# A change to a kernel

A Trainium2 kernel in raw Bass. Each change is traced through the code before it is run; then its result is given, and at the end why.

## The inputs

From the reference program:

~~~python
kernel_name = 'mk_sandwich_d1_jaxref_r8_bdc7f3'
_drawn_inputs = setup_inputs
def setup_inputs(seed: int=0):
    np.random.seed(seed)
    _w = jnp.asarray
    def _L0_attn_setup():
        import jax, jax.numpy as jnp
        import numpy as np
        B, T, C = (64, 32, 128)
        N_HEAD, HEAD_SIZE, KV_RANK = (16, 64, 128)
        BLOCK_SIZE = 32
        key = jax.random.key(seed)
        ks = jax.random.split(key, 5)
        HD = N_HEAD * HEAD_SIZE
        def init(k, shape):
            fan_in = shape[0]
            bound = 1.0 / np.sqrt(fan_in)
            return jax.random.uniform(k, shape, jnp.float32, -bound, bound)
        return {'x': jax.random.normal(ks[0], (B, T, C), jnp.float32), 'w_kv_down': init(ks[1], (C, KV_RANK)), 'w_kv_up': init(ks[2], (KV_RANK, 2 * HD)), 'w_q': init(ks[3], (C, HD)), 'w_out': init(ks[4], (HD, C))}
    _L0_attn_in = _L0_attn_setup()
    def _L0_ffn_setup():
        import jax, jax.numpy as jnp
        import numpy as np
        B, S, D, F, E = (1, 128, 128, 512, 8)
        EPS = 1e-05
        def _sublayer(xs, g, b, W1e, b1e, W2e, b2e):
            mu = jnp.mean(xs, axis=-1, keepdims=True)
            var = jnp.mean(jnp.square(xs - mu), axis=-1, keepdims=True)
            h = (xs - mu) * jax.lax.rsqrt(var + EPS) * g + b
            return xs + jax.nn.relu(h @ W1e.T + b1e) @ W2e.T + b2e
        key = jax.random.key(seed)
        ks = jax.random.split(key, 4)
        x = jax.random.normal(ks[0], (B, S, D), jnp.float32)
        centroids = jax.random.normal(ks[1], (E, D), jnp.float32) * 0.1
        gamma = jnp.ones((E, D), jnp.float32)
        beta = jnp.zeros((E, D), jnp.float32)
        W1 = jax.random.normal(ks[2], (E, F, D), jnp.float32) * 0.02
        b1 = jnp.zeros((E, F), jnp.float32)
        W2 = jax.random.normal(ks[3], (E, D, F), jnp.float32) * 0.02
        b2 = jnp.zeros((E, D), jnp.float32)
        return {'x': x, 'centroids': centroids, 'gamma': gamma, 'beta': beta, 'W1': W1, 'b1': b1, 'W2': W2, 'b2': b2}
    _L0_ffn_in = _L0_ffn_setup()
    _d = {'L0_attn_x': _L0_attn_in['x'], 'L0_attn_w_kv_down': _L0_attn_in['w_kv_down'], 'L0_attn_w_kv_up': _L0_attn_in['w_kv_up'], 'L0_attn_w_q': _L0_attn_in['w_q'], 'L0_attn_w_out': _L0_attn_in['w_out'], 'L0_ffn_centroids': _L0_ffn_in['centroids'], 'L0_ffn_gamma': _L0_ffn_in['gamma'], 'L0_ffn_beta': _L0_ffn_in['beta'], 'L0_ffn_W1': _L0_ffn_in['W1'], 'L0_ffn_b1': _L0_ffn_in['b1'], 'L0_ffn_W2': _L0_ffn_in['W2'], 'L0_ffn_b2': _L0_ffn_in['b2']}
    _x0 = _d['L0_attn_x']
    _d['L0_attn_x'] = jax.random.normal(jax.random.fold_in(jax.random.key(seed), 1), (32, 256, 128), dtype=_x0.dtype)
    del _x0
    return _d
def setup_inputs(seed=0):
    import zlib
    import numpy as np
    out = dict(_drawn_inputs(seed))
    spreads = {'L0_ffn_gamma': (1.0, 0.6),
     'L0_ffn_beta': (0.0, 2.0),
     'L0_ffn_b1': (0.0, 0.755),
     'L0_ffn_b2': (0.0, 0.1)}
    factors = {}
    for name, (base, spread) in spreads.items():
        noise = np.random.default_rng([zlib.crc32(name.encode()), seed]).standard_normal(out[name].shape)
        drawn = base * np.exp(spread * noise) if base else spread * noise
        out[name] = jnp.asarray(drawn.astype(out[name].dtype))
    for name, factor in factors.items():
        out[name] = (out[name] * factor).astype(out[name].dtype)
    return out
~~~

## The kernel

This version passes the check below. Parts that the changes do not touch are left out, as marked.

~~~python
# ... lines 1 to 3 stand in the diff
ALU = mybir.AluOpType
ACT = mybir.ActivationFunctionType
AX = mybir.AxisListType
F32 = mybir.dt.float32
F32R = mybir.dt.float32r
BF16 = mybir.dt.bfloat16
U32 = mybir.dt.uint32
I32 = mybir.dt.int32
P = 128
# ... lines 13 to 16 left out
C_EPS = 257
# ... lines 18 to 21 left out
def block_kernel(nc, x, wd_t, wup, wq_t, wo, cent_t, gamma_t, beta_t, ffn_w, out):
    ntok, C = x.shape
    T = 256
    NB = ntok // T
    HD = wup.shape[1] // 2
    D = 64
    NH = HD // D
    E = cent_t.shape[1]
    FB = ffn_w.shape[2] // (2 * P)
    PAIRS = NH // 2
    SLOTS = 2 * PAIRS
    ITERS = NB // 2
    PAD = 2 * T
    REGION = ntok + T
    TILES = ntok // T + E - 1
    assert C == P and PAIRS == 8 and NB % 2 == 0 and ITERS >= 2
    rows = nc.dram_tensor("routed_rows", [E * REGION + T, ROW], F32, kind="Internal").ap()
    with ExitStack() as ctx:
        def sb(name, shape, dt=F32):
            return ctx.enter_context(nc.sbuf_tensor(name, shape, dt))
# ... lines 42 to 45 left out
        psT = ps("psT", [P, 2, T])
# ... lines 47 to 57 left out
        def by_half(buf, b):
            return buf[:, b].rearrange("p h (k e c) -> p e (h k) c", k=3, e=2)
        qk_hi = sb("qk_hi", [P, PAIRS, 2, P], F32R)
        qk_lo = sb("qk_lo", [P, PAIRS, 2, P], F32R)
        b_hi = sb("b_hi", [P, NH, P], F32R)
        b_lo = sb("b_lo", [P, NH, P], F32R)
# ... lines 64 to 71 stand in the diff
        onesb = sb("onesb", [P, P], BF16)
        neg_half = sb("neg_half", [P, 2])
# ... lines 74 to 113 left out
        best = sb("best", [P, 2])
        ea = sb("ea", [P, 2])
# ... lines 116 to 121 left out
        base = sb("base", [P, 2, E])
        dsel = sb("dsel", [P, 2, E])
        dst = sb("dst", [P, 2, 2], U32)
        idf = sb("idf", [P, 2, 2])
        two_t = sb("two_t", [P, 2])
# ... lines 127 to 136 stand in the diff
            st3_done mv3_done r3_steps f_ready f_tr ft_ready scored argmax_steps onehot_ready ranked dest_steps
            dest_ready rows_written row_done nn_stored exp_done alpha_steps gain_steps gain_ready"""
        S = {n: sem(n) for n in names.split()}
        FU = 8
        EARLY = 2 * FU
        DRAIN = 6
        regb = sb("regb", [P, E])
# ... lines 144 to 148 left out
        csum = sb("csum", [P, 3, E])
        cntd = sb("cntd", [P, E])
        cntdi = sb("cntdi", [P, 2, E], I32)
        full = sb("full", [P, E])
        cfull = sb("cfull", [P, 3, E])
# ... lines 154 to 156 left out
        left = sb("left", [P, E])
# ... lines 158 to 162 left out
        texp = sb("texp", [P, TILES])
        tpre = sb("tpre", [P, TILES])
        trow = sb("trow", [P, 3, TILES])
        table = sb("table", [P, TILES, 2], I32)
        fin = softmax[:].rearrange("p a k -> p (a k)")[:, 0:FU * 2 * ROW].rearrange("p (f t c) -> p f t c", f=FU, t=2)
        gg, on = xin, xres
# ... lines 169 to 189 stand in the diff
        stored = [sem(f"stored{i}") for i in range(FU)]
        psH = psS[:].rearrange("p b (j t) -> p (b j) t", j=2)
        psN, psY, psO = psP[:, 0, :], psT, psZ
# ... lines 193 to 213 stand in the diff
                row = eng.value_load(ends[0:1, e:e + 1], min_val=0, max_val=(e + 1) * REGION - PAD)
                eng.dma_start(rows[bass.ds(row, PAD), :].rearrange("(t p) c -> p t c", p=P),
# ... lines 216 to 221 stand in the diff
                if live(FU):
# ... lines 223 to 233 stand in the diff
                        drain(n)
                if k == EARLY - 1:
                    sp.wait_ge(S["rows_written"], 16 + 32 * NB)
                    sp.wait_ge(S["pad_stored"], 16 * E)
            ffn_phases(sp, slot, behind)
        def ffn_pe(pe, drain):
            mm = nc.tensor.matmul
# ... lines 241 to 250 stand in the diff
                        last = nc.tensor.transpose(psN[:, t * P:(t + 1) * P], fin[:, s, t, 0:P], ident[:])
                    last.then_inc(S["n_tr"], 1)
                if live(1):
                    pe.wait_ge(S["nt_ready"], m0 + s)
                    pe.wait_ge(S["w1st_ready"], m0 + s)
                    if live(2):
                        pe.wait_ge(S["relu_a"], m0 + s - 1)
                        pe.wait_ge(S["relu_d"], m0 + s - 1)
# ... lines 259 to 265 stand in the diff
                    pe.wait_ge(S["yt_ready"], m0 + s - 2)
                    if live(4):
                        pe.wait_ge(S["g_steps"], 2 * (m0 + s - 3) - 1)
                    for t in range(2):
                        last = nc.tensor.transpose(psO[:, t, 0:P], yt[:, t * P:(t + 1) * P], ident[:])
                    last.then_inc(S["y_tr"], 1)
# ... lines 272 to 290 stand in the diff
                if live(0):
# ... lines 292 to 304 stand in the diff
                    for t in range(2):
                        last = nc.scalar.activation(gsd[:, b, t:t + 1], gmv[:, b, t, 1:2], ACT.Sqrt,
                                                    bias=fin[:, sf, t, C_EPS:C_EPS + 1])
# ... lines 308 to 371 stand in the diff
            v = nc.vector
            def late_table(part):
                src = tix[:, 0:TILES - EARLY]
                dst_ = slice(EARLY, TILES)
                wide = [P, TILES - EARLY, E]
# ... lines 377 to 414 stand in the diff
                    dve.wait_ge(S["y_tr"], m + 1)
                    if live(6):
                        dve.wait_ge(S["on_ready"], m - 1)
                    for t in range(2):
                        last = v.scalar_tensor_tensor(gg[:, b, t, :], psO[:, t, 0:P], fin[:, sf, t, C_GAIN:C_GAIN + 1],
                                                      fin[:, sf, t, 0:P], ALU.mult, ALU.add)
                    last.then_inc(S["g_steps"], 1)
                    dve.wait_ge(S["g_steps"], 2 * m + 1)
# ... lines 423 to 441 stand in the diff
                    dve.wait_ge(S["gsd_ready"], m0 + s - 4)
                    v.reciprocal(grs[:, b, :], gsd[:, b, :]).then_inc(S["grs_ready"], 1)
# ... lines 444 to 446 left out
                    elif not live(6):
                        dve.wait_ge(S["x1_ready"], NB)
# ... lines 449 to 453 left out
        def ffn_pool(pool, drain):
            g = nc.gpsimd
            def slot(m0, n0, s, live):
                if live(5):
                    m, b, c, sf = m0 + s - 5, (s - 5) % 2, (s - 5) % 4, (s - 5) % FU
                    pool.wait_ge(S["on_ready"], m + 1)
                    if live(8):
                        pool.wait_ge(stored[s], n0 + n0)
                    g.tensor_tensor(res[:, c], on[:, b], fin[:, sf, :, C_X:C_X + P], ALU.add).then_inc(S["res_ready"], 1)
                    g.tensor_copy(ids[:, c, :], fin[:, sf, :, C_ID].bitcast(U32)).then_inc(S["ids_ready"], 1)
                if live(6):
                    m6, c6 = m0 + s - 6, (s - 6) % 4
                    wait_apart(pool, S["res_ready"], m6 + 1)
                    pool.wait_ge(S["ids_ready"], m6 + 1)
                    for t in range(2):
                        g.indirect_dma_start(out, bass.IndirectOffsetOnAxis(ap=ids[:, c6, t:t + 1], axis=0),
                                             res[:, c6, t, :], None, bounds_check=ntok - 1,
                                             oob_is_err=False).then_inc(stored[(s - 6) % FU], 16)
# ... lines 472 to 476 left out
        def wait_apart(eng, what, value):
            if not isinstance(value, int):
                eng.compute_val(value)
            eng.wait_ge(S["x_loaded"], 16)
            eng.wait_ge(what, value)
# ... lines 482 to 498 left out
        def drain_with(slot):
# ... lines 500 to 505 left out
        def _(sp):
            def load_x(buf, bpar, b, done):
                src = x[bass.ds(b * T, T), :].rearrange("(t p) c -> p t c", p=P)
                sp.dma_start(buf[:, bpar], src).then_inc(done, 16)
            load_x(xin, 0, 0, S["x_loaded"])
# ... lines 511 to 521 stand in the diff
                if r == 0 and live_b(-2):
                    sp.wait_ge(S["xn_ready"], b0 + db + 1)
                    sp.wait_ge(S["x_loaded"], 16 * (b0 + db + 2))
                    load_x(xin, db, b0 + db + 2, S["x_loaded"])
                if r == 3 and live_b(1):
                    if live_b(2):
                        sp.wait_ge(S["x1_ready"], b0 + db - 1)
                    load_x(xres, (db - 1) % 2, b0 + db - 1, S["xr_loaded"])
                if not live(0) and s == 6:
                    pad(sp, range(E))
            phases(sp, slot)
            FFN["sp"](sp, drain_with(slot))
        @block.tensor
        def _(pe):
            mm = nc.tensor.matmul
# ... lines 537 to 571 left out
            def turn_halves(src, done):
                for t in range(2):
                    for e in range(2):
                        half = slice(64 * e, 64 * e + 64)
                        last = nc.tensor.transpose(psPx[:, t, e, :], src[half, t, :], ident[half, half])
                last.then_inc(done, 1)
# ... lines 578 to 589 stand in the diff
                        for e in range(2):
                            h = slice(64 * e, 64 * e + 64)
                            last = mm(psS[:, e, a:z], qq[h, tb, 0, q * P:(q + 1) * P], kk[h, tb, 1, 0:z - a],
# ... lines 593 to 595 left out
            def slot(g0, b0, s, live, live_b):
# ... lines 597 to 607 left out
                if s == B_SLOTS and not live(s + 1):
                    pe.wait_ge(S["b_split"], HD // P)
# ... lines 610 to 668 left out
                if live(6):
                    ub, ur = (s - 6) % 2, (s - 6) % PAIRS
                    pe.wait_ge(S["z_split"], g0 + s - 5)
                    if ur == 0 and live(6 + PAIRS):
                        pe.wait_ge(S["u_copied"], b0 + (s - 6) // PAIRS)
                    for h in range(2):
                        hh = 2 * ur + h
                        for n, (bb, zz) in enumerate(((b_lo, z_hi), (b_hi, z_lo), (b_hi, z_hi))):
                            last = mm(psU[:, 0:T], bb[:, hh, :], zz[:, ub, h, :],
                                      start=(ur == 0 and h == 0 and n == 0),
                                      stop=(ur == PAIRS - 1 and h == 1 and n == 2))
# ... lines 680 to 687 stand in the diff
                if r == 3 and live_b(2) and not live(0):
                    pe.wait_ge(S["f_ready"], b0 + db - 1)
# ... lines 690 to 711 left out
        def _(act):
            cp = lambda o, i: nc.scalar.activation(o, i, ACT.Copy)
# ... lines 714 to 735 left out
            def slot(g0, b0, s, live, live_b):
                r, db = s % PAIRS, s // PAIRS
                def exps(h, lag):
                    pb = (s - lag) % 4
                    act.wait_ge(S["nmax_ready"], 2 * (g0 + s - lag) + 1 + h)
                    for q, (a, z) in enumerate(QCOLS):
                        last = nc.scalar.activation(prob[:, pb, h, a:z], nscore[:, (s - lag) % 2, h, a:z], ACT.Exp,
                                                    bias=nmax[:, pb, h, q:q + 1], scale=-1.0,
# ... lines 744 to 761 left out
                if live(4):
                    act.wait_ge(S["pt_ready"], 2 * (g0 + s - 3))
                    if r == 2 and live_b(-1):
                        act.wait_ge(S["xn_tr"], b0 + db + 2)
                        if live_b(1):
                            act.wait_ge(S["s_ready"], 2 * PAIRS * (b0 + db))
# ... lines 768 to 771 left out
                    if r == 2 and live_b(-1):
                        cp(by_turn(xt_hi[:, (db + 1) % 2, :]), psPx).then_inc(S["xt_hi_done"], 1)
                    if r == 4 and live_b(2):
                        cp(by_turn(ft[:]), psPx).then_inc(S["ft_ready"], 1)
                    cp(by_half(p_hi, s % 2), psPh).then_inc(S["p_hi_done"], 1)
# ... lines 777 to 780 left out
                    matrices_top(2 * s + 1)
                if live(2):
# ... lines 783 to 789 stand in the diff
                    act.wait_ge(S["z_ready"], g0 + s - 4)
# ... lines 791 to 801 stand in the diff
        def _(dve):
            v = nc.vector
            def stats(src, st, st_done):
                for t in range(2):
                    last = v.bn_stats(st[:, t, :], src(t))
# ... lines 807 to 848 left out
            def slot(g0, b0, s, live, live_b):
# ... lines 850 to 869 left out
                if live(4):
                    dve.wait_ge(S["p_hi_done"], g0 + s - 3)
                    v.tensor_tensor(by_half(p_lo, s % 2), psPh, by_half(p_hi, s % 2).bitcast(F32),
                                    ALU.subtract).then_inc(S["p_split"], 1)
                    if s % PAIRS == 2 and live_b(-1):
# ... lines 875 to 877 left out
                        v.tensor_tensor(by_turn(xt_lo[:, par, :]), psPx, by_turn(xt_hi[:, par, :]).bitcast(F32),
                                        ALU.subtract).then_inc(S["x_split"], 1)
# ... lines 880 to 888 left out
                misc_late(g0, b0, s, live, live_b)
                if live(5):
# ... lines 891 to 904 stand in the diff
                    return
                n = b0 + db - 2
                scv = psM[:, 0:2 * E].rearrange("p (t e) -> p t e", t=2)
                dsv = psM[:, 3 * E:5 * E].rearrange("p (t e) -> p t e", t=2)
                first = psM[:, 5 * E:5 * E + 2]
                if r == 5:
                    if k == 0:
                        dve.wait_ge(S["scored"], n + 1)
                        v.tensor_reduce(best[:], scv, AX.X, ALU.max).then_inc(S["argmax_steps"], 1)
                    elif k == 1:
                        dve.wait_ge(S["argmax_steps"], 3 * n + 1)
# ... lines 916 to 918 left out
                        last.then_inc(S["argmax_steps"], 1)
                    elif k == 2:
                        dve.wait_ge(S["argmax_steps"], 3 * n + 2)
                        v.tensor_reduce(first, hitr[:], AX.X, ALU.max).then_inc(S["argmax_steps"], 1)
                    elif k == 3:
                        dve.wait_ge(S["argmax_steps"], 3 * n + 3)
# ... lines 925 to 927 left out
                else:
                    if k == 2:
                        dve.wait_ge(S["ranked"], n + 1)
                        v.tensor_tensor(dsv, scv, base[:, db, :].unsqueeze(1).broadcast_to([P, 2, E]), ALU.add)
                        v.tensor_tensor(base[:, 1 - db, :], psM[:, 2 * E:3 * E], base[:, db, :],
                                        ALU.add).then_inc(S["dest_steps"], 1)
                    elif k == 3:
                        dve.wait_ge(S["dest_steps"], 2 * n + 1)
                        v.tensor_tensor(dsel[:], dsv, oh[:], ALU.mult).then_inc(S["dest_steps"], 1)
                    elif k == 4:
                        dve.wait_ge(S["dest_steps"], 2 * n + 2)
                        v.tensor_reduce(dst[:, db, :], dsel[:], AX.X, ALU.max).then_inc(S["dest_ready"], 1)
                        if db == 0 and not live_b(0):
# ... lines 941 to 951 stand in the diff
                    prep_turned(1, 2)
                if r == 3 and live_b(-2):
                    dve.wait_ge(S["xn_ready"], b0 + db + 2)
                    prep_stats(db, b0 + db + 3)
                if r == 6 and live_b(2):
                    dve.wait_ge(S["exp_done"], b0 + db - 1)
                    v.tensor_scalar(ea1[:], ea[:], 1.0, None, ALU.add).then_inc(S["alpha_steps"], 1)
# ... lines 959 to 983 left out
            FFN["dve"](dve, drain_with(slot))
        @block.gpsimd
        def _(pool):
            g = nc.gpsimd
            def inv_sqrt(dst_, ve, src, mv_done, ve_done, done, n):
                pool.wait_ge(mv_done, n)
                g.tensor_tensor(ve[:], src, eps_t[:], ALU.add).then_inc(ve_done, 1)
                pool.wait_ge(ve_done, n)
                g.tensor_tensor(dst_, ve[:], neg_half[:], ALU.pow).then_inc(done, 1)
            def prep_split(par, n):
# ... lines 994 to 996 left out
                g.tensor_tensor(xk_lo[:, par], xn[:], xk_hi[:, par].bitcast(F32),
                                ALU.subtract).then_inc(S["xk_split"], 1)
            steps = ctx.enter_context(nc.semaphore("const_steps"))
            nst = [0]
            def step(ins):
                nst[0] += 1
                ins.then_inc(steps, 1)
# ... lines 1004 to 1009 stand in the diff
                            channel_multiplier=1).then_inc(S["ident_ready"], 1)
            step(g.memset(mask[:], 0.0))
            for a in (0, T):
                step(g.affine_select(mask[:, a:a + P], mask[:, a:a + P], [[-1, P]], ALU.is_ge, MASKED, base=0,
# ... lines 1014 to 1026 left out
            g.memset(padr[:, :, C_ID:C_ID + 1].bitcast(U32), NOWHERE).then_inc(S["pads_ready"], 1)
# ... lines 1028 to 1047 left out
            def slot(g0, b0, s, live, live_b):
# ... lines 1049 to 1060 left out
                def link(ins):
                    k[0] = k[0] + 1
                    ins.then_inc(S["r3_steps"], 1)
                    pool.wait_ge(S["r3_steps"], k[0])
                if r == 2 and live_b(2):
# ... lines 1066 to 1068 left out
                    g.tensor_tensor(rs3[:], ve3[:], neg_half[:], ALU.pow).then_inc(S["r3_steps"], 1)
# ... lines 1070 to 1072 left out
                if r == 3 and live_b(2):
                    pool.wait_ge(S["rows_written"], 16 + 32 * (b0 + db - 2))
# ... lines 1075 to 1078 left out
                if r == 4 and live_b(2):
                    n = b0 + db - 1
                    wait_apart(pool, S["f_ready"], n)
                    g.tensor_tensor(pay[:, db, :, 0:P], fn[:], rstd2[:].unsqueeze(2).broadcast_to([P, 2, P]),
                                    ALU.mult).then_inc(S["nn_stored"], 1)
                    g.tensor_tensor(sq2[:], rstd2[:], rstd2[:], ALU.mult).then_inc(S["gain_steps"], 1)
                    pool.wait_ge(S["gain_steps"], 2 * n - 1)
                    g.tensor_tensor(pay[:, db, :, C_EPS], sq2[:], eps_t[:], ALU.mult).then_inc(S["gain_steps"], 1)
                if r == 5 and live_b(2):
# ... lines 1088 to 1093 stand in the diff
                    prep_split((db + 1) % 2, b0 + db + 2)
                if r == 6 and live_b(-2):
                    prep_norm(db, b0 + db + 3)
                if r == 6 and live_b(2):
                    n = b0 + db - 1
                    pool.wait_ge(S["alpha_steps"], 2 * n)
                    g.tensor_tensor(pay[:, db, :, C_GAIN], rstd2[:], alpha[:], ALU.mult).then_inc(S["gain_ready"], 1)
                if r == 7 and live_b(2):
                    if not live(0) and db == 1:
                        pool.wait_ge(S["pad_stored"], 16 * E)
                    n = b0 + db - 1
                    wait_apart(pool, S["dest_ready"], n)
# ... lines 1106 to 1109 left out
                    for t in range(2):
                        g.indirect_dma_start(rows, bass.IndirectOffsetOnAxis(ap=dst[:, db, t:t + 1], axis=0),
                                             pay[:, db, t, :], None).then_inc(S["rows_written"], 16)
                if live(2):
                    p2 = (s - 2) % 4
                    pool.wait_ge(S["rinv_ready"], g0 + s - 1)
                    for q, (a, z) in enumerate(((0, P), (P, 384))):
# ... lines 1117 to 1122 stand in the diff
            FFN["pool"](pool, drain_with(slot))
def kernel(L0_attn_x, L0_attn_w_kv_down, L0_attn_w_kv_up, L0_attn_w_q, L0_attn_w_out, L0_ffn_centroids,
           L0_ffn_gamma, L0_ffn_beta, L0_ffn_W1, L0_ffn_b1, L0_ffn_W2, L0_ffn_b2):
    import numpy as np
    import concourse.bacc as bacc
    from concourse.bass_utils import run_bass_kernel_spmd
    shape = L0_attn_x.shape
    C = shape[-1]
    HD = L0_attn_w_q.shape[1]
    E, F, _ = L0_ffn_W1.shape
# ... lines 1133 to 1156 left out
~~~

## The check

Each version is built for the chip and then run in the instruction-level simulator with its race detector on. The run must end, and the outputs must be finite and agree with the reference within bounds. A version can fail by a data race, a semaphore race, a deadlock, NaN or inf, wrong values, a read of memory that it has not written, or a refusal by the build. The simulator fills memory that was never written with NaN and refuses most reads of bytes that still belong to an earlier tile.

## Change 1, to the kernel above

~~~diff
--- before.py
+++ after.py
@@ -1,3 +1,4 @@
+import math
 from contextlib import ExitStack
 import concourse.bass as bass
 from concourse import mybir
@@ -64,8 +65,9 @@
         cent = sb("cent", [P, E])
         gam = sb("gam", [P, E])
         bet = sb("bet", [P, E])
-        wx = sb("wx", [P, E, 2 * FB * P + FB + 1])
-        B1, W2 = FB * P, FB * P + FB
+        w1raw = sb("w1raw", [P, E, FB * P])
+        BETA, B1, W2, B2, RW = 1, 2, 2 + FB, 2 + FB + FB * P, 4 + FB + FB * P
+        wr = sb("wr", [P, E, RW])
         ident = sb("ident", [P, P])
         mask = sb("mask", [P, 384])
         before = sb("before", [P, P], BF16)
@@ -127,10 +129,11 @@
         wd_s = sb("wd_s", [P, P])
         wup_s = sb("wup_s", [P, 2 * HD])
         wq_s = sb("wq_s", [P, HD // P, P])
-        wo_s = sb("wo_s", [P, HD // P, P])
-        v_t = sb("v_t", [P, HD // P, P])
+        wst = sb("wst", [P, 8, RW])
+        wo_s, v_t = (wst[:].rearrange("p n c -> p (n c)")[:, n * HD:(n + 1) * HD].rearrange("p (j c) -> p j c", c=P)
+                     for n in range(2))
         names = """w_loaded q_loaded o_loaded ffnw_loaded ones_ready ident_ready consts_ready k_done k_hi_done q_done q_hi_done qk_split v_done v_copied b_done b_hi_done b_split
-            bias_done bias_added weights_ready
+            vectors_ready
             x_loaded xr_loaded st1_done mv1_done ve1_done rs1_done xn_ready xk_hi_done xn_tr xt_hi_done x_split xk_split
             t_ready t_hi_done t_split s_ready nmax_ready probs_ready rinv_ready norm_ready pt_ready p_hi_done p_split
             z_ready z_hi_done z_split u_done u_copied a_tr st2_done mv2_done ve2_done rs2_done a_norm x1_ready
@@ -169,21 +172,24 @@
         res = wq_s[:].rearrange("p (n t) c -> p n t c", t=2)
         ids = sb("ids", [P, 4, 2], U32)
         nt_hi, nt_lo = xt_hi, xt_lo
-        w1 = sb("w1", [P, E, 2, FB * P], F32R)
+        HF = FB * P // 2
+        w1 = sb("w1", [P, E, 2, 2, HF], F32R)
+        w1_parts = w1[:].rearrange("p e h m f -> p (e h m) f")
+        w1_pieces = w1raw[:].rearrange("p e (k f) -> p (e k) f", f=HF // 2)
+        assert 2 * E == ITERS
         w1st = p_both[:].rearrange("p m b h k -> p (m b h k)")[:, 0:4 * FB * P].rearrange(
-            "p (b m f) -> p b m f", b=2, m=2)
-        W2W = FB + FB * P + 1
-        w2st = sb("w2st", [P, 4, W2W])
+            "p (b h m f) -> p b h m f", b=2, h=2, m=2)
+        off = sb("off", [P, T])
+        inv_e = sb("inv_e", [P, 2])
         assert 2 * HD == 2 * FB * T and HD // P == 2 * FB
         hid = wup_s[:].rearrange("p (b j t) -> p b j t", b=2, j=FB)
         yt = sb("yt", [P, T])
         gst = sb("gst", [P, 2, 6])
-        carry = sb("carry", [P, 1])
         gmv = sb("gmv", [P, 2, 2, 2])
         gsd = sb("gsd", [P, 2, 2])
         grs = sb("grs", [P, 2, 2])
-        for n in """pads_ready pad_stored ends_ready table_steps table_ready w1_hi_done w1_split w1st_ready w2st_ready
-            nt_hi_done nt_ready relu_a relu_d n_tr h_done yt_done yt_ready y_tr g_steps gmv_ready gsd_ready
+        for n in """pads_ready pad_stored ends_ready table_steps table_ready w1_hi_done w1_split w1st_ready
+            nt_hi_done off_ready nt_ready relu_a relu_d n_tr h_done yt_done yt_ready y_tr g_steps gmv_ready gsd_ready
             grs_ready on_ready res_ready ids_ready""".split():
             S[n] = sem(n)
         f_loaded = [sem(f"f_loaded{i}") for i in range(FU)]
@@ -193,21 +199,11 @@
         def hinted_loop(eng, first, end):
             return nc.Fori(first, end, engines=bass.OrderedEngineSet([eng.engine]), hint_back_edge=True)
         def ffn_phases(eng, slot, behind):
-            rest = TILES % FU
-            for k in range(EARLY):
-                slot(k // FU * FU, k // FU * 16, k % FU, lambda lag: k >= lag)
+            for k in range(TILES + 6):
+                if k == EARLY:
+                    eng.wait_ge(S["table_ready"], 2)
+                slot(k // FU * FU, k // FU * 16, k % FU, lambda lag: lag <= k < TILES + lag)
                 behind(k)
-            eng.wait_ge(S["table_ready"], 2)
-            with hinted_loop(eng, EARLY // FU, TILES // FU) as it:
-                m0 = eng.snap(it * FU)
-                n0 = eng.snap(it * 16)
-                for s in range(FU):
-                    slot(m0, n0, s, lambda lag: True)
-            n = TILES // FU
-            for s in range(FU):
-                slot(n * FU, n * 16, s, lambda lag: s - lag < rest)
-            for s in range(rest + 6 - FU):
-                slot((n + 1) * FU, (n + 1) * 16, s, lambda lag: s + FU - lag < rest)
         def pad(eng, experts):
             eng.wait_ge(S["ends_ready"], 1)
             for e in experts:
@@ -216,6 +212,14 @@
                               padr[:]).then_inc(S["pad_stored"], 16)
         def ffn_sp(sp, drain):
             sp.wait_ge(S["table_ready"], 1)
+            sp.wait_ge(S["vectors_ready"], 1)
+            def weights(m0, s):
+                e = sp.value_load(table[0:1, bass.ds(m0 + s, 1), 1], min_val=0, max_val=E - 1)
+                sp.dma_start(wst[:, s], wr[:, bass.ds(e, 1)].rearrange("p a c -> p (a c)")).then_inc(f_loaded[s], 16)
+            for s in range(FU):
+                weights(0, s)
+            sp.wait_ge(S["pt_ready"], 2 * PAIRS * NB)
+            sp.wait_ge(S["rows_written"], 16 + 32 * (NB - 3))
             def slot(m0, n0, s, live):
                 if not live(0):
                     return
@@ -223,11 +227,10 @@
                     sp.wait_ge(S["res_ready"], m0 + s - 7)
                     sp.wait_ge(S["ids_ready"], m0 + s - 7)
                 row = sp.value_load(table[0:1, bass.ds(m0 + s, 1), 0], min_val=0, max_val=E * REGION)
-                if s == 0 and not live(1):
-                    sp.wait_ge(S["pt_ready"], 2 * PAIRS * NB)
-                    sp.wait_ge(S["rows_written"], 16 + 32 * (NB - 2))
                 sp.dma_start(fin[:, s], rows[bass.ds(row, T), :].rearrange("(t p) c -> p t c", p=P)
                              ).then_inc(f_loaded[s], 16)
+                if live(FU):
+                    weights(m0, s)
             def behind(k):
                 if k == FU - 1:
                     for n in range(SLOTS - DRAIN):
@@ -241,10 +244,9 @@
             pe.wait_ge(S["p_split"], PAIRS * NB)
             pe.wait_ge(S["nmax_ready"], 2 * PAIRS * NB)
             pe.wait_ge(S["z_split"], PAIRS * NB)
-            pe.wait_ge(S["bias_added"], 1)
             def slot(m0, n0, s, live):
                 if live(0):
-                    pe.wait_ge(f_loaded[s], n0 + 16)
+                    pe.wait_ge(f_loaded[s], 2 * n0 + 32)
                     if live(1):
                         pe.wait_ge(S["nt_ready"], m0 + s)
                     for t in range(2):
@@ -259,7 +261,7 @@
                     b = (s - 1) % 2
                     for j in range(FB):
                         for n, (m, nt) in enumerate(((1, nt_hi), (0, nt_lo), (0, nt_hi))):
-                            last = mm(psH[:, j, :], w1st[:, b, m, j * P:(j + 1) * P], nt[:, b, :],
+                            last = mm(psH[:, j, :], w1st[:, b, j // 2, m, j % 2 * P:(j % 2 + 1) * P], nt[:, b, :],
                                       start=(n == 0), stop=(n == 2))
                     last.then_inc(S["h_done"], 1)
                 if live(3):
@@ -272,19 +274,17 @@
                 if live(2):
                     pe.wait_ge(S["relu_a"], m0 + s - 1)
                     pe.wait_ge(S["relu_d"], m0 + s - 1)
-                    pe.wait_ge(S["w2st_ready"], m0 + s - 1)
                     if live(3):
                         pe.wait_ge(S["yt_ready"], m0 + s - 2)
                     for j in range(FB):
-                        a = FB + j * P
-                        last = mm(psY[:, 0, :], w2st[:, (s - 2) % 4, a:a + P], hid[:, s % 2, j, :],
+                        a = W2 + j * P
+                        last = mm(psY[:, 0, :], wst[:, (s - 2) % FU, a:a + P], hid[:, s % 2, j, :],
                                   start=(j == 0), stop=(j == FB - 1))
                     last.then_inc(S["yt_done"], 1)
             ffn_phases(pe, slot, drain)
         def ffn_act(act, drain):
             act.wait_ge(S["table_ready"], 1)
-            act.wait_ge(S["bias_added"], 1)
-            act.wait_ge(S["w1_split"], E)
+            act.wait_ge(S["w1_split"], 2 * ITERS)
             act.wait_ge(S["z_ready"], PAIRS * NB)
             def slot(m0, n0, s, live):
                 cp = lambda o, i: nc.scalar.activation(o, i, ACT.Copy)
@@ -292,13 +292,18 @@
                     act.wait_ge(S["n_tr"], m0 + s + 1)
                     if live(2):
                         act.wait_ge(S["h_done"], m0 + s - 1)
-                    cp(nt_hi[:, s % 2, :], psN[:, 0:T]).then_inc(S["nt_hi_done"], 1)
+                    nc.scalar.activation(nt_hi[:, s % 2, :], psN[:, 0:T], ACT.Identity, scale=wst[:, s, 0:1],
+                                         bias=wst[:, s, BETA:BETA + 1]).then_inc(S["nt_hi_done"], 1)
                 if live(3):
                     act.wait_ge(S["yt_done"], m0 + s - 2)
                     if live(4):
                         act.wait_ge(S["y_tr"], m0 + s - 3)
                     nc.scalar.activation(yt[:], psY[:, 0, :], ACT.Identity,
-                                         bias=w2st[:, (s - 3) % 4, W2W - 1:W2W]).then_inc(S["yt_ready"], 1)
+                                         bias=wst[:, (s - 3) % FU, B2:B2 + 1]).then_inc(S["yt_ready"], 1)
+                if live(0):
+                    act.wait_ge(S["nt_hi_done"], m0 + s + 1)
+                    nc.scalar.activation(off[:], nt_hi[:, s % 2, :].bitcast(F32), ACT.Identity, scale=-1.0,
+                                         bias=wst[:, s, BETA:BETA + 1]).then_inc(S["off_ready"], 1)
                 if live(5):
                     b, sf = (s - 5) % 2, (s - 5) % FU
                     act.wait_ge(S["gmv_ready"], m0 + s - 4)
@@ -308,64 +313,72 @@
                     last.then_inc(S["gsd_ready"], 1)
                 if live(1):
                     act.wait_ge(S["h_done"], m0 + s)
-                    act.wait_ge(S["w2st_ready"], m0 + s)
                     if live(3):
                         act.wait_ge(S["yt_done"], m0 + s - 2)
                     for j in range(2):
                         last = nc.scalar.activation(hid[:, (s - 1) % 2, j, :], psH[:, j, :], ACT.Relu,
-                                                    bias=w2st[:, (s - 1) % 4, j:j + 1])
+                                                    bias=wst[:, (s - 1) % FU, B1 + j:B1 + j + 1])
                     last.then_inc(S["relu_a"], 1)
                 if live(0):
                     e = act.value_load(table[0:1, bass.ds(m0 + s, 1), 1], min_val=0, max_val=E - 1)
                     if live(2):
                         act.wait_ge(S["h_done"], m0 + s - 1)
-                    cp(w1st[:, s % 2].rearrange("p m f -> p (m f)"),
-                       w1[:, bass.ds(e, 1)].rearrange("p a m f -> p (a m f)")).then_inc(S["w1st_ready"], 1)
-                    if live(4):
-                        act.wait_ge(S["yt_done"], m0 + s - 3)
-                        act.wait_ge(S["relu_d"], m0 + s - 3)
-                    cp(w2st[:, s % 4, :], wx[:, bass.ds(e, 1), B1:].rearrange("p a c -> p (a c)")
-                       ).then_inc(S["w2st_ready"], 1)
+                    cp(w1st[:, s % 2].rearrange("p h m f -> p (h m f)"),
+                       w1[:, bass.ds(e, 1)].rearrange("p a h m f -> p (a h m f)")).then_inc(S["w1st_ready"], 1)
             ffn_phases(act, slot, drain)
         tables = [0]
+        def behind_steps():
+            nc.vector.wait_ge(S["table_steps"], tables[0])
         def link(ins):
             tables[0] += 1
             ins.then_inc(S["table_steps"], 1)
-            nc.vector.wait_ge(S["table_steps"], tables[0])
-        def running_sum(buf, src):
-            for n, d in enumerate((1, 2, 4)):
-                nc.vector.tensor_copy(buf[:, n, 0:d], src[:, 0:d])
-                link(nc.vector.tensor_tensor(buf[:, n, d:E], src[:, d:E], src[:, 0:E - d], ALU.add))
-                src = buf[:, n, :]
+        def running_sum(buf, n, src):
+            v, d = nc.vector, 1 << n
+            v.tensor_copy(buf[:, n, 0:d], src[:, 0:d])
+            link(v.tensor_tensor(buf[:, n, d:E], src[:, d:E], src[:, 0:E - d], ALU.add))
         def early_table(part):
             v = nc.vector
             src = tix[:, 0:EARLY]
             dst_ = slice(0, EARLY)
             wide = [P, EARLY, E]
             if part == 0:
-                v.wait_ge(S["dest_ready"], NB - 2)
-                link(v.tensor_tensor(cntd[:], base[:, 0, :], regb[:], ALU.subtract))
+                v.wait_ge(S["dest_ready"], NB - 3)
+                link(v.tensor_tensor(cntd[:], base[:, 1, :], regb[:], ALU.subtract))
+                return
+            behind_steps()
+            if part == 1:
                 link(v.tensor_copy(cntdi[:, 0, :], cntd[:]))
+            elif part == 2:
                 link(v.tensor_single_scalar(cntdi[:, 1, :], cntdi[:, 0, :], 8, ALU.arith_shift_right))
+            elif part == 3:
                 link(v.tensor_copy(full[:], cntdi[:, 1, :]))
-                running_sum(cfull, full[:])
-            elif part == 1:
+            elif part <= 6:
+                running_sum(cfull, part - 4, full[:] if part == 4 else cfull[:, part - 5, :])
+            elif part == 7:
                 link(v.tensor_tensor(past[:, dst_], src.unsqueeze(2).broadcast_to(wide),
                                      cfull[:, 2, :].unsqueeze(1).broadcast_to(wide), ALU.is_ge))
+            elif part == 8:
                 v.tensor_reduce(texp[:, dst_], past[:, dst_], AX.X, ALU.add)
                 link(v.tensor_tensor(pastn[:, dst_], past[:, dst_], full[:].unsqueeze(1).broadcast_to(wide), ALU.mult))
+            elif part == 9:
                 link(v.tensor_reduce(tpre[:, dst_], pastn[:, dst_], AX.X, ALU.add))
+            elif part == 10:
                 link(v.tensor_tensor(trow[:, 0, dst_], src, tpre[:, dst_], ALU.subtract))
+            elif part == 11:
                 link(v.tensor_scalar(trow[:, 1, dst_], trow[:, 0, dst_], float(T), None, ALU.mult))
+            elif part == 12:
                 link(v.scalar_tensor_tensor(trow[:, 2, dst_], texp[:, dst_], float(REGION), trow[:, 1, dst_],
                                             ALU.mult, ALU.add))
+            elif part == 13:
                 v.tensor_scalar(table[:, dst_, 0], trow[:, 2, dst_], float(E * REGION), None, ALU.min)
                 v.tensor_scalar(table[:, dst_, 1], texp[:, dst_], float(E - 1), None, ALU.min
                                 ).then_inc(S["table_ready"], 1)
-            else:
+            elif part == 14:
                 link(v.tensor_scalar(capped[:], cfull[:, 2, :], float(EARLY), None, ALU.min))
+            elif part == 15:
                 v.tensor_copy(taken[:, 0:1], capped[:, 0:1])
                 link(v.tensor_tensor(taken[:, 1:E], capped[:, 1:E], capped[:, 0:E - 1], ALU.subtract))
+            else:
                 v.tensor_copy(shift[:, E - 1:E], taken[:, E - 1:E])
                 link(v.tensor_tensor(shift[:, 0:E - 1], taken[:, 0:E - 1], taken[:, 1:E], ALU.subtract))
         def ffn_dve(dve, drain):
@@ -377,38 +390,55 @@
                 if part == 0:
                     dve.wait_ge(S["dest_ready"], NB)
                     link(v.tensor_tensor(cnt[:], base[:, 0, :], regb[:], ALU.subtract))
+                    behind_steps()
                     link(v.tensor_scalar(cnti[:, 0, :], cnt[:], float(T - 1), None, ALU.add))
+                    behind_steps()
                     link(v.tensor_single_scalar(cnti[:, 1, :], cnti[:, 0, :], 8, ALU.arith_shift_right))
+                    return
+                behind_steps()
+                if part == 1:
                     link(v.tensor_copy(ntile[:], cnti[:, 1, :]))
+                    behind_steps()
                     link(v.tensor_tensor(left[:], ntile[:], taken[:], ALU.subtract))
+                    behind_steps()
                     link(v.tensor_tensor(hop[:], left[:], shift[:], ALU.add))
-                elif part == 1:
-                    running_sum(csum, left[:])
+                    running_sum(csum, 0, left[:])
+                elif part == 2:
+                    running_sum(csum, 1, csum[:, 0, :])
+                    behind_steps()
+                    running_sum(csum, 2, csum[:, 1, :])
+                elif part == 3:
                     link(v.tensor_tensor(past[:, dst_], src.unsqueeze(2).broadcast_to(wide),
                                          csum[:, 2, :].unsqueeze(1).broadcast_to(wide), ALU.is_ge))
+                    behind_steps()
                     link(v.tensor_tensor(pastn[:, dst_], past[:, dst_], hop[:].unsqueeze(1).broadcast_to(wide), ALU.mult))
-                else:
+                elif part == 4:
                     v.tensor_reduce(texp[:, dst_], past[:, dst_], AX.X, ALU.add)
                     link(v.tensor_reduce(tpre[:, dst_], pastn[:, dst_], AX.X, ALU.add))
+                else:
                     link(v.scalar_tensor_tensor(trow[:, 0, dst_], src, taken[:, 0:1], tpre[:, dst_],
                                                 ALU.add, ALU.subtract))
+                    behind_steps()
                     link(v.tensor_scalar(trow[:, 1, dst_], trow[:, 0, dst_], float(T), None, ALU.mult))
+                    behind_steps()
                     link(v.scalar_tensor_tensor(trow[:, 2, dst_], texp[:, dst_], float(REGION), trow[:, 1, dst_],
                                                 ALU.mult, ALU.add))
+                    behind_steps()
                     v.tensor_scalar(table[:, dst_, 0], trow[:, 2, dst_], float(E * REGION), None, ALU.min)
                     v.tensor_scalar(table[:, dst_, 1], texp[:, dst_], float(E - 1), None, ALU.min
                                     ).then_inc(S["table_ready"], 1)
             def behind(k):
                 drain(k)
-                if SLOTS - DRAIN <= k < SLOTS - DRAIN + 3:
-                    late_table(k - (SLOTS - DRAIN))
+                first = SLOTS - DRAIN - 1
+                if first <= k < first + 6:
+                    late_table(k - first)
             def slot(m0, n0, s, live):
                 if live(0):
-                    dve.wait_ge(S["nt_hi_done"], m0 + s + 1)
+                    dve.wait_ge(S["off_ready"], m0 + s + 1)
                     if live(2):
                         dve.wait_ge(S["h_done"], m0 + s - 1)
-                    v.tensor_tensor(nt_lo[:, s % 2, :], psN[:, 0:T], nt_hi[:, s % 2, :].bitcast(F32),
-                                    ALU.subtract).then_inc(S["nt_ready"], 1)
+                    v.scalar_tensor_tensor(nt_lo[:, s % 2, :], psN[:, 0:T], wst[:, s, 0:1], off[:], ALU.mult,
+                                           ALU.add).then_inc(S["nt_ready"], 1)
                 if live(4):
                     b, sf = s % 2, (s - 4) % FU
                     m = m0 + s - 4
@@ -423,19 +453,17 @@
                     for t in range(2):
                         last = v.bn_stats(gst[:, t, :], gg[:, b, t, :])
                     last.then_inc(S["g_steps"], 1)
-                    dve.wait_ge(S["g_steps"], 2 * m + 2)
-                    v.tensor_copy(carry[:], gst[:, 0, 0:1])
+                    wait_apart(dve, S["g_steps"], 2 * m + 2)
                     for t in range(2):
                         last = v.bn_aggr(gmv[:, b, t, :], gst[:, t, :])
                     last.then_inc(S["gmv_ready"], 1)
                 if live(1):
                     dve.wait_ge(S["h_done"], m0 + s)
-                    dve.wait_ge(S["w2st_ready"], m0 + s)
                     if live(3):
                         dve.wait_ge(S["yt_done"], m0 + s - 2)
                     for j in range(2, FB):
                         last = v.tensor_scalar(hid[:, (s - 1) % 2, j, :], psH[:, j, :],
-                                               w2st[:, (s - 1) % 4, j:j + 1], 0.0, ALU.add, ALU.max)
+                                               wst[:, (s - 1) % FU, B1 + j:B1 + j + 1], 0.0, ALU.add, ALU.max)
                     last.then_inc(S["relu_d"], 1)
                 if live(5):
                     b = (s - 5) % 2
@@ -511,11 +539,11 @@
             for dst_, src in ((wd_s[:], wd_t), (wup_s[:], wup)):
                 sp.dma_start(dst_, src).then_inc(S["w_loaded"], 16)
             sp.dma_start(wq_s[:], wq_t).then_inc(S["q_loaded"], 16)
-            sp.dma_start(wo_s[:], wo).then_inc(S["o_loaded"], 16)
+            sp.dma_start(wo_s, wo).then_inc(S["o_loaded"], 16)
             sp.wait_ge(S["x_loaded"], 16)
             load_x(xin, 1, 1, S["x_loaded"])
             for dst_, src in ((cent[:], cent_t), (gam[:], gamma_t), (bet[:], beta_t),
-                              (wx[:, 0:E // 2], ffn_w[:, 0:E // 2]), (wx[:, E // 2:], ffn_w[:, E // 2:])):
+                              (w1raw[:], ffn_w[:, :, 0:FB * P]), (wr[:, :, B1:B2 + 1], ffn_w[:, :, FB * P:])):
                 sp.dma_start(dst_, src).then_inc(S["ffnw_loaded"], 16)
             def slot(g0, b0, s, live, live_b):
                 r, db = s % PAIRS, s // PAIRS
@@ -578,12 +606,6 @@
             pe.wait_ge(S["xn_ready"], 1)
             turn_x()
             pe.wait_ge(S["qk_split"], 3)
-            def first_bias(experts):
-                for e in experts:
-                    for j in range(FB):
-                        last = mm(psT[:, 0, e * FB + j:e * FB + j + 1], wx[:, e, j * P:(j + 1) * P], bet[:, e:e + 1],
-                                  start=True, stop=True)
-                last.then_inc(S["bias_done"], 1)
             def scores(tb):
                 for q, (a, z) in enumerate(QCOLS):
                     for n, (qq, kk) in enumerate(((t_lo, t_hi), (t_hi, t_lo), (t_hi, t_hi))):
@@ -680,8 +702,6 @@
                     last.then_inc(S["u_done"], 1)
                 if s == SLOTS - 1 and not live_b(2):
                     pe.wait_ge(S["ffnw_loaded"], 5 * 16)
-                if not live(0) and 1 <= s <= E // 2:
-                    first_bias(range(2 * s - 2, 2 * s))
                 if s == 1 and not live(2):
                     pe.wait_ge(S["xn_ready"], 2)
                     turn_x()
@@ -783,7 +803,7 @@
                     exps(1, 2)
                 if live(1):
                     exps(0, 1)
-                if r == 5 and live_b(2):
+                if r == 5 and live_b(2) and not (db == 1 and not live(0)):
                     act.wait_ge(S["argmax_steps"], 3 * (b0 + db) - 5)
                     nc.scalar.activation(ea[:], best[:], ACT.Exp, scale=-1.0).then_inc(S["exp_done"], 1)
                 if live(5):
@@ -791,11 +811,6 @@
                     if live(7):
                         act.wait_ge(S["u_done"], g0 + s - 6)
                     cp(z_hi[:, (s - 5) % 2], psZ[:]).then_inc(S["z_hi_done"], 1)
-                if PAIRS <= s and not live(s + 1):
-                    e = s - PAIRS
-                    act.wait_ge(S["ffnw_loaded"], 5 * 16)
-                    nc.scalar.activation(w1[:, e, 0, :], wx[:, e, 0:FB * P], ACT.Copy,
-                                         scale=gam[:, e:e + 1]).then_inc(S["w1_hi_done"], 1)
             phases(act, slot)
             FFN["act"](act, drain_with(slot))
         @block.vector
@@ -891,14 +906,14 @@
                     dve.wait_ge(S["z_hi_done"], g0 + s - 4)
                     v.tensor_tensor(z_lo[:, (s - 5) % 2], psZ[:], z_hi[:, (s - 5) % 2].bitcast(F32),
                                     ALU.subtract).then_inc(S["z_split"], 1)
-                if PAIRS <= s and not live(s + 1):
-                    e = s - PAIRS
-                    dve.wait_ge(S["w1_hi_done"], e + 1)
-                    v.scalar_tensor_tensor(w1[:, e, 1, :], wx[:, e, 0:FB * P], gam[:, e:e + 1],
-                                           w1[:, e, 0, :].bitcast(F32), ALU.mult,
-                                           ALU.subtract).then_inc(S["w1_split"], 1)
-                if not live(0) and 1 <= s <= 3:
-                    early_table(s - 1)
+                if live(0) and not live_b(-2) and s >= PAIRS - 1:
+                    early_table(s - PAIRS + 1)
+                if not live(0) and s < 3:
+                    early_table(9 + 2 * s)
+                    if s < 2:
+                        early_table(10 + 2 * s)
+                if not live(0) and 3 <= s <= 5:
+                    early_table(11 + s)
             def route(b0, s, live_b, k):
                 r, db = s % PAIRS, s // PAIRS
                 if r not in (5, 6) or not live_b(2):
@@ -941,11 +956,6 @@
                             v.tensor_copy(ends[:], base[:, 1 - db, :]).then_inc(S["ends_ready"], 1)
             def misc_early(g0, b0, s, live, live_b):
                 r, db = s % PAIRS, s // PAIRS
-                if not live(0) and s == 5:
-                    dve.wait_ge(S["bias_done"], E // 2)
-                    b1v = wx[:, :, B1:W2]
-                    v.tensor_tensor(b1v, psT[:, 0, 0:E * FB].rearrange("p (e j) -> p e j", e=E), b1v,
-                                    ALU.add).then_inc(S["bias_added"], 1)
                 if r == 2 and live_b(2):
                     aggregate(st3, mv3, S["st3_done"], S["mv3_done"], b0 + db - 1)
                 if s == 2 and not live(3):
@@ -1004,6 +1014,7 @@
                 pool.wait_ge(steps, nst[0])
             g.memset(onesb[:], 1.0).then_inc(S["ones_ready"], 1)
             step(g.memset(neg_half[:], -0.5))
+            step(g.memset(inv_e[:], math.exp(-1.0)))
             step(g.memset(eps_t[:], EPS))
             step(g.memset(ident[:], 0.0))
             g.affine_select(ident[:], ident[:], [[-1, P]], ALU.not_equal, 1.0, base=0,
@@ -1088,6 +1099,9 @@
                     g.tensor_copy(pay[:, db, :, C_ID].bitcast(U32), idf[:, db, :]).then_inc(S["row_done"], 1)
                     pool.wait_ge(S["row_done"], b0 + db - 1)
                     g.tensor_tensor(idf[:, db, :], idf[:, db, :], two_t[:], ALU.add)
+                if r == 5 and db == 1 and not live(0):
+                    pool.wait_ge(S["argmax_steps"], 3 * NB - 2)
+                    g.tensor_tensor(ea[:], inv_e[:], best[:], ALU.pow).then_inc(S["exp_done"], 1)
                 if r == 5 and live_b(-1):
                     if live_b(1):
                         wait_apart(pool, S["z_ready"], PAIRS * (b0 + db))
@@ -1117,6 +1131,17 @@
                         pr = prob[:, p2, :, a:z]
                         last = g.tensor_tensor(pr, pr, rinv[:, p2, :, q:q + 1].broadcast_to([P, 2, z - a]), ALU.mult)
                     last.then_inc(S["norm_ready"], 1)
+                if s == PAIRS + 1 and live(0):
+                    if not live(s + 1):
+                        pool.wait_ge(S["ffnw_loaded"], 5 * 16)
+                        g.tensor_copy(wr[:, :, 0], gam[:])
+                        g.tensor_copy(wr[:, :, BETA], bet[:]).then_inc(S["vectors_ready"], 1)
+                    part = w1_parts[:, bass.ds(b0, 1), :].rearrange("p a f -> p (a f)")
+                    low = w1_parts[:, bass.ds(b0 + 1, 1), :].rearrange("p a f -> p (a f)")
+                    piece = w1_pieces[:, bass.ds(b0, 2), :].rearrange("p a f -> p (a f)")
+                    g.tensor_copy(part, piece).then_inc(S["w1_hi_done"], 2)
+                    wait_apart(pool, S["w1_hi_done"], b0 + 2)
+                    g.tensor_tensor(low, piece, part.bitcast(F32), ALU.subtract).then_inc(S["w1_split"], 2)
                 if r == 4 and live_b(-2):
                     prep_rstd(b0 + db + 3)
             phases(pool, slot)
~~~

### Trace

1. The diff in order.
- `import math`.
- `wx` becomes `w1raw` [P,8,512] plus `wr` [P,8,520]; `wo_s`/`v_t` become views of the new `wst` [P,8,520].
- Semaphores: `bias_*`, `weights_ready` and `w2st_ready` go; `vectors_ready` and `off_ready` come.
- `w1` is relaid to (e h m f) with HF=256; `off` and `inv_e` are added; `w2st` and `carry` go.
- `ffn_phases` is fully unrolled.
- `ffn_sp` prefetches `wst` rows on `f_loaded`.
- PE, ACT and DVE FFN slots read `wst`; gamma and beta are applied to the transposed rows.
- The table code is split into parts; the early table uses `base[:, 1, :]` and NB-3.
- The bias matmuls and ACT/DVE w1 splitting go; Pool splits w1 once per iteration and does the last `ea` by pow.

2. Shapes: ntok=8192, NB=32, ITERS=16, E=8, FB=4, TILES=39. `assert 2 * E == ITERS` holds. B1=2, W2=6, B2=518, RW=520. `wr[:, :, B1:B2 + 1]` is 517 wide; `ffn_w[:, :, FB*P:]` is 1029-512=517. Order b1, W2, b2 matches the old B1/W2/last offsets. Columns 0 and 1 come from Pool. Column 519 has no printed writer, yet `sp.dma_start(wst[:, s], wr[:, bass.ds(e, 1)]...)` moves all 520. Is it consumed? Readers of `wst` take 0, BETA, B1+j up to 5, 6..517 and 518. No instruction computes on 519. The copy does move never-written bytes, and simulator memory there is NaN; since no instruction computes on them, the move is harmless to values, but a finiteness or initialisation test applied to a DMA would object. This remains open.

3. `wst` against its aliases. `wo_s` is elements 0..1023 and `v_t` 1024..2047 of the flat 4160, so slots 0 to 3. They serve the setup product behind `b_hi`/`b_lo`. The first `weights(0, s)` follows `table_ready` 1, posted by DVE in the drain, long after PE waited `b_split` and its scores went through DVE. Closed by `sp.wait_ge(S["table_ready"], 1)`.

4. `f_loaded` counts. Round 0: eight weight DMAs, then fin DMAs, 32 per slot. From k=8, each slot issues fin and weights, 32 again. PE waits `2 * n0 + 32`: k=0 gives 32, k=20 (n0=32) gives 96, k=38 (n0=64) gives 160, each the full total. Does a later round fill an earlier count? Slot k's DMAs follow `res_ready` >= k-7, which is tile k-8 through `res`, hence after PE's earlier wait. The same wait protects `wst[:, s]`: tile k-8's uses (nt, relu, W2, B2) all precede its `res`. Closed.

5. Unrolled `live`: `lag <= k < TILES + lag`, k=0..44. SP's `live(FU)` sits under `live(0)`. At k=38, slot 6, lag 6, tile 32. At k=44, lag 6 gives tile 38 and `live(5)` is false. The `table_ready` 2 wait is at k=16, and late parts run at k=9..14. No engine waits before its producer.

6. FFN arithmetic. `nt_hi` = gamma*n+beta; `off` = beta-nt_hi; `nt_lo` = psN*gamma+off, the residual. `scalar_tensor_tensor` has one PSUM tensor input, which the Trainium skill's PSUM page allows. Is `off`, single-buffered, overwritten early? ACT's slot k waits `n_tr` k+1; PE's transpose waits `nt_ready` k, so DVE has read `off` for k-1. Closed. Reads of `wst` by ACT and DVE follow `n_tr`, `off_ready` or `h_done`, all after PE's `f_loaded` wait.

7. ACT order: `nt_hi`, yt, `off`, gsd, relu, w1st. gsd at k needs `gmv_ready` k-4, posted by DVE in slot k-1. Relu needs `h_done` k, which needs `nt_ready` k and `w1st_ready` k, both from slot k-1. No cycle.

8. w1 split. At s=9 with b0=0,2,..,30, `part` is index b0 of 32, `low` b0+1, and `piece` two 128-wide pieces: (e,h)=(0,0) first, (7,1) last. PE reads `j // 2, m, j % 2 * P`, the same order. `w1_hi_done` gains 2 per trip and the wait is b0+2; `w1_split` ends at 32 = 2*ITERS. An increment of 2 on a compute instruction: the Trainium skill's overview says compute semaphores step by 1, though nothing printed shows a refusal. That is a small build risk. `ffnw_loaded` 80 is waited on the first trip, before any read.

9. Early table. Block n writes `base[:, 1 - db]`; `dest_ready`=29 means block 28 (db=0), so `base[:, 1]`. Part 0 runs at s=7 with b0=30, after s=6 produced block 28; block 30 rewrites that half only at drain s=6, on the same engine. Parts 0..8 run at s=7..15; 9,10 / 11,12 / 13 at drain s=0..2; 14..16 at s=3..5. All 17 are covered. Full tiles from 29 blocks number at least 22, above EARLY=16. Rows: SP waits `16 + 32 * (NB - 3)`. Can later scatters fill that count? Pool waits for all previous blocks at r==3 before the next scatter. Closed.

10. DVE dependencies after the split: each part after part 0 opens with `behind_steps()`. In late part 1, `running_sum(csum, 0, left)` follows the unwaited `hop`, but `left` was waited before `hop`. Part 3 waits csum 2 first. Part 16's `shift` is waited by late part 0. Late part 0 at k=9 follows drain(8), s=14, block 31. Replacing `carry` by `wait_apart` keeps the wait `2 * m + 2` before `bn_aggr`.

11. Last `ea`: Pool at drain s=13 waits 3*32-2=94 = 3*31+1, the `best` step. inv_e^best = exp(-best), with a positive base. ACT skips exactly that case, so `exp_done` reaches 32. ACT's 31st increment is consumed by DVE at s=6 before DVE posts 94, so the two engines' increments are ordered, as are the old read and write of `ea`.

12. Removed waits: `bias_added` guarded psT and `wx`; both uses are gone. psY's first write follows PE's own earlier waits on split results. Parts of those loops are left out, so the rest is not traced.

13. SBUF: removed 32928+8272+8192+4=49396 bytes; added 16384+16640+16640+1024+8=50696. Growth is 1300 bytes per partition; the total cannot be formed.

14. Weighing: counts, layouts, orders and arithmetic close. The riskiest new access is the 520-wide copy from `wr` with column 519 unwritten. No compute touches it, as the highest consumed column is `wst[..., B2:B2 + 1]`, 518. If the check polices DMA reads, the failure is a never-written read, met at the first `weights(0, 0)` on every schedule. Second is the increment by 2. A pass is the likelier forecast.

Verdict before the run: it passes the check (chance of passing: 66 in 100).

### Result

The version read memory that it had not written, or went out of bounds.

~~~text
RuntimeError: Attempt to read data for sbuf tensor wr (id: 14) accessed memory that's partially uninitialized
~~~

## Trying a fix

Step 2 found it: `wr (id: 14)` is "partially uninitialized" because column 519 has no writer, yet `weights` copies all `RW` = 520 columns. Written columns end at `B2` = 518. A repair must make width equal contents; setting `RW` to 519 corrects `wr` and `wst` together.

~~~diff
--- before.py
+++ after.py
@@ -67,5 +67,5 @@
         bet = sb("bet", [P, E])
         w1raw = sb("w1raw", [P, E, FB * P])
-        BETA, B1, W2, B2, RW = 1, 2, 2 + FB, 2 + FB + FB * P, 4 + FB + FB * P
+        BETA, B1, W2, B2, RW = 1, 2, 2 + FB, 2 + FB + FB * P, 3 + FB + FB * P
         wr = sb("wr", [P, E, RW])
         ident = sb("ident", [P, P])
~~~

Columns 0 and 1 come from Pool, 2 to 518 from the load, so the 519-wide copy reads only written bytes. `wst` keeps 4152 elements, above the 2048 that `wo_s` and `v_t` need, and both tensors shrink. The old `w2st` rows were 517 wide, so an odd stride is no novelty. The remaining risk is a later fault in the unrolled phase that the stop at the weight copy hid; a pass is likelier. Chance of passing: 76 in 100.

The patched version passed the check.

The run confirms that no other fault under this check hid behind the first; the patched version was not run on a chip. The patch cures the fault: the copy no longer moves an unwritten column, and no wait or order is added. Nothing of the change is given up, for column 519 had no printed reader but the copy. `wst` takes its width from the same `RW`, so no second place needs mending. Making the width equal to the contents was not the only repair, as the try has it: writing column 519 of `wr` before the copy, or copying only its first 519 columns, would also remove the unwritten read.

## Why change 1 failed

The check's own list decides the case: a read of memory that the version has not written is among the ways in which it can fail, and the run shows that the source of a DMA counts as such a read, whether or not anything computes on the copied value. Before the change `wx` was exactly as wide as `ffn_w`, 1029 columns, and two whole loads filled it, so no copy out of it could meet an unwritten column.

On a chip (not run) the failing copy moves stale bytes into a column that no printed instruction consumes, since the highest used is `B2`. Only the checker objects.

The trace in hindsight. Step 2 found the exact place and left it open with "No instruction computes on 519". Step 14 discounted it with "No compute touches it" and left "If the check polices DMA reads" as a condition it did not settle. The printed check already lists "a read of memory that it has not written" with no exception for a DMA, and `wr[:, bass.ds(e, 1)]` reads the whole row on every schedule. Step 14 even ranked that failure first and still forecast a pass.

The doubt in step 8 over `.then_inc(S["w1_hi_done"], 2)` is no build refusal: the patched version keeps that line and passes.

To carry over. When separate inputs are packed into one row that a DMA then moves whole, compare the row's allocated width with the union of the columns written; a spare column read only by the copy still fails this check.
